# A change to a kernel

A Trainium2 kernel in raw Bass. Each change is traced through the code before it is run; then its result is given, and at the end why.

## The inputs

From the reference program:

~~~python
kernel_name = 'mk_cond_seq_d2_seqx_r8_4e81e3'
~~~

The reference program's inputs, by name, type and shape:

~~~text
x: float32 [2, 512, 144]
cond_1152: float32 [2, 144]
L0_cond_w_adaln: float32 [144, 864]
L0_cond_b_adaln: float32 [864]
L0_cond_w_qkv: float32 [144, 432]
L0_cond_b_qkv: float32 [432]
L0_cond_w_proj: float32 [144, 144]
L0_cond_b_proj: float32 [144]
L0_cond_w_gate: float32 [144, 4]
L0_cond_w1: float32 [4, 144, 576]
L0_cond_b1: float32 [4, 576]
L0_cond_w2: float32 [4, 576, 144]
L0_cond_b2: float32 [4, 144]
L1_cond_w_qkv: float32 [144, 432]
L1_cond_b_qkv: float32 [432]
L1_cond_w_proj: float32 [144, 144]
L1_cond_b_proj: float32 [144]
L1_cond_w_fc1: float32 [144, 576]
L1_cond_b_fc1: float32 [576]
L1_cond_w_fc2: float32 [576, 144]
L1_cond_b_fc2: float32 [144]
L1_cond_w_ada: float32 [144, 864]
L1_cond_b_ada: float32 [864]
~~~

## The kernel

This version passes the check below. Parts that the changes do not touch are left out, as marked.

~~~python
from contextlib import ExitStack
import concourse.bass as bass
from concourse import mybir
F32 = mybir.dt.float32
BF16 = mybir.dt.bfloat16
I32 = mybir.dt.int32
ALU = mybir.AluOpType
ACT = mybir.ActivationFunctionType
AX = mybir.AxisListType
P = 128
B, N, C = 2, 512, 144
NT = N // P
NH, HD = 16, 9
CR = C - P
E, HID = 4, 4 * C
CH = E * HID // P
E2 = E // 2
CHH = CH // 2
CH1 = -(-HID // P)
L = 2
EPS = 1e-6
SCALE = HD ** -0.5
PARTS = 3
PAIRS = PARTS * PARTS * HD
MROW = 96
MPARTS = 2
SROWS = MROW + MPARTS
G = 4
HG = NH // G
UNIT_LEAD = 7
OW = 32
STACK = {0: ((0, 2), (16, 1), (32, 0)), 1: ((49, 1), (65, 0)), 2: ((82, 0),)}
BIAS_ROWS = (48, 81, 98)
ROWS = 99
MASK1, MASK2 = 49, 82
WCOLS = {}
_at = 0
for _name, _n in (("qkv0", 3 * C), ("proj0", C), ("gate", E), ("w1", E * HID),
                  ("qkv1", 3 * C), ("proj1", C), ("fc1", HID)):
    WCOLS[_name] = (_at, _n)
    _at += _n
WN = _at
def schedule():
    s = [("ada", 0, 0), ("lnstat",), ("ln", 0, 0), ("ada", 0, 1), ("ada", 0, 2), ("turn", 0, 0, "a"), ("ln", 0, 1),
         ("qkv", 0, 0), ("turn", 0, 1, "a"), ("qkv", 0, 1)]
    for u in range(UNIT_LEAD):
        s += [("max", 0, u)] + ([("ada", 1, u)] if u < 3 else [])
    for l in range(L):
        n0 = B * l
        after = {(4, 3): [("osplit", l, 0)], (5, 0): [("turn", l, 0, "a")], (5, 1): [("proj", l, 0), ("ln", l, 2)],
                 (6, 3): [("turn", l, 0, "b")]}
        if l == 0:
            after[7, 0] = [("gate", 0)]
        else:
            after[0, 2] = [("turn", l, 1, "a")]
            after[0, 3] = [("qkv", l, 1)]
        for g in range(B * HG):
            for k in range(NT):
                s += [("slot", n0, g, k)] + after.get((g, k), [])
        s += [("tail", n0, 0)]
        if l == 0:
            s += [("fc1", 0, 0, 0, 5), ("tail", n0, 1), ("tail", n0, 2), ("osplit", l, 1), ("fc1", 0, 0, 5, CHH),
                  ("turn", l, 1, "a"), ("fc2", 0, 0, 0), ("proj", l, 1), ("ln", l, 3), ("fc2", 0, 0, 1),
                  ("fc1", 0, 1, 0, CHH), ("turn", l, 1, "b"), ("fc2", 0, 1, 0), ("gate", 1), ("fc2", 0, 1, 1),
                  ("ln", 1, 0), ("fc1", 1, 0, 0, CHH), ("turn", 1, 0, "a"), ("fc2", 1, 0, 0), ("qkv", 1, 0),
                  ("fc2", 1, 0, 1)]
            s += [("fc1", 1, 1, 0, 6), ("max", B, 0), ("fc1", 1, 1, 6, CHH), ("max", B, 1), ("fc2", 1, 1, 0),
                  ("max", B, 2), ("max", B, 3), ("fc2", 1, 1, 1), ("ln", 1, 1), ("max", B, 4), ("max", B, 5),
                  ("max", B, 6)]
        else:
            s += [("mlp1", 0), ("tail", n0, 1), ("tail", n0, 2), ("osplit", l, 1), ("turn", l, 1, "a"),
                  ("proj", l, 1), ("ln", l, 3), ("mlp2", 0), ("turn", l, 1, "b"), ("mlp1", 1), ("mlp2", 1)]
    return s
SCHED = schedule()
def unit_of(stage):
    u = stage[2] if stage[0] == "max" else NT * stage[2] + stage[3] + UNIT_LEAD if stage[0] == "slot" else None
    return u if u is not None and u < B * NH else None
def turns_pair(stage):
    if stage[0] not in ("max", "slot"):
        return None
    u = stage[2] if stage[0] == "max" else NT * stage[2] + stage[3] + UNIT_LEAD
    return (NH * stage[1] + u) // 2 - 1 if u % 2 == 0 and 2 <= u <= B * NH else None
def finishes(stage):
    if stage[0] == "slot" and stage[2]:
        return stage[2] - 1, stage[3]
    if stage[0] == "tail":
        return B * HG - 1, stage[2]
    return None, None
def banks_used(stage):
    kind, s, t = stage[0], 0, 0
    if kind == "ada":
        t = B
    elif kind == "turn":
        t = 2
    elif kind == "qkv":
        t = 3 + NT // 2
    elif kind == "proj":
        s = NT // 2
    elif kind == "gate":
        s = 1
    elif kind == "fc1":
        t = stage[4] - stage[3]
    elif kind == "fc2":
        s = NT
    elif kind == "mlp1":
        t = CH1
    elif kind == "mlp2":
        s = NT
    if kind == "slot":
        t += G
    u = unit_of(stage)
    if u is not None:
        s += NT
    if turns_pair(stage) is not None:
        t += 1
    if finishes(stage)[1] == 2:
        s += 1
    return s, t
S_AT, T_AT = [0], [0]
# ... lines 120 to 123 left out
WHERE = {}
for _i, _stage in enumerate(SCHED):
    WHERE[_stage] = _i
PAIR_STAGE = [i for i, stage in enumerate(SCHED) if turns_pair(stage) is not None]
def pair_turned(pair):
    return T_AT[PAIR_STAGE[pair] + 1]
def tile_used(i):
    _, l, b, buf = SCHED[i]
    if buf == "b":
        return max(j for j, s in enumerate(SCHED)
                   if j > i and (s[:2] == ("fc1", b) if l == 0 else s == ("mlp1", b)))
    return min(j for j, s in enumerate(SCHED) if j > i and s[0] in ("qkv", "proj"))
BACK_STAGE = [i for i, stage in enumerate(SCHED) if finishes(stage)[1] == 2]
def turned_back(gn):
    return S_AT[BACK_STAGE[gn] + 1]
def scores_ended(n):
    n0, b = n - n % B, n % B
    return T_AT[WHERE[("slot", n0, HG * (b + 1) - 1, NT - 1)]] + G
def hidden_parts(e):
    lo, parts = (e % E2) * HID, []
    while lo < (e % E2 + 1) * HID:
        hi = min((lo // P + 1) * P, (e % E2 + 1) * HID)
        parts.append((lo // P, lo % P, lo % P + hi - lo))
        lo = hi
    return parts
def build(nc, t, out):
    ctx = ExitStack()
    with ctx:
        def sb(name, shape, dt=F32):
            return ctx.enter_context(nc.sbuf_tensor(name, shape, dt))
        def sem(name):
            return ctx.enter_context(nc.semaphore(name))
        banks = [ctx.enter_context(nc.psum_tensor(f"bank{i}", [P, 512], F32)) for i in range(8)]
        S_BANKS, T_BANKS, O_BANKS = banks[0:3], banks[3:6], banks[6:8]
        NS, NTB = len(S_BANKS), len(T_BANKS)
        qk_dram = nc.dram_tensor("qk_parts", (B * L, 2, PARTS, HD * NH, N), BF16, kind="Internal").ap()
        ident = sb("ident", [P, P])
        identb = sb("identb", [P, P], BF16)
        ones = sb("ones", [P, P])
        mask1 = sb("mask1", [P, 1])
        mask2 = sb("mask2", [P, 1])
        before = sb("before", [P, E, E])
        wqkv = [sb(f"wqkv{l}", [P, 3 * C]) for l in range(L)]
        wqk = [sb(f"wqk{l}", [P, 2 * C]) for l in range(L)]
        wqk_stk = [sb(f"wqk_stk{l}", [ROWS, 2 * C], BF16) for l in range(L)]
        wproj = [sb(f"wproj{l}", [P, C]) for l in range(L)]
        wgate = sb("wgate", [P, E])
        w1 = sb("w1", [P, E * HID])
        w2 = sb("w2", [P, CH * C])
        wfc1 = sb("wfc1", [P, HID])
        wfc2 = sb("wfc2", [P, CH1, C])
        wstk = sb("wstk", [ROWS, WN], BF16)
        b2bc = sb("b2bc", [P, E, C])
        bfc2 = sb("bfc2", [P, C])
        wada = [w1[:, l * 6 * C:(l + 1) * 6 * C] for l in range(L)]
        wadar = [w2[0:CR + 1, l * 6 * C:(l + 1) * 6 * C] for l in range(L)]
        cT = sb("cT", [P, B])
        cTr = sb("cTr", [CR, B])
        ex = sb("ex", [P, B])
        exr = sb("exr", [CR, B])
        siluB = sb("siluB", [P, B, P])
        siluBr = sb("siluBr", [CR + 1, B, P])
        mod = [sb(f"mod{l}", [P, B, 6, C]) for l in range(L)]
        x = sb("x", [P, B, NT, C])
# ... lines 188 to 190 left out
        oN = [sb(f"oN{b}", [P, NT, C]) for b in range(B)]
# ... lines 192 to 200 left out
        mpart = sb("mpart", [P, 2, MPARTS, 2 * NT], BF16)
# ... lines 202 to 206 left out
        qkf, qkp = [], []
        for place in (prob, prob, prob, big):
            qkf.append(place[:, 0:3 * N].rearrange("p (c n) -> p c n", c=3))
            qkp.append(place[:, 3 * N:3 * N + 9 * N // 2].bitcast(BF16)
                       .rearrange("p (c i n) -> p c i n", c=3, i=PARTS))
        stats = sb("stats", [P, B, NT, 6])
        mv = sb("mv", [P, B, NT, 2])
        var = sb("var", [P, B, NT])
        rs = sb("rs", [P, B, NT])
        nw = sb("nw", [P, B, 2, NT])
        lg = sb("lg", [P, NT, E])
        cmp = sb("cmp", [P, 2, NT, E, E])
        rank = sb("rank", [P, NT, E])
        gmax = sb("gmax", [P, NT])
        gex = sb("gex", [P, NT, E])
        gsum = sb("gsum", [P, NT])
        cw = [sb(f"cw{b}", [P, NT, E]) for b in range(B)]
        y = sb("y", [P, NT, C])
        attn = sb("attn", [P, NT, C])
        ld_x = [sem(f"ld_x{b}") for b in range(B)]
        ld_c = sem("ld_c")
        ld_ada = [sem(f"ld_ada{l}") for l in range(L)]
        ld_qkv = sem("ld_qkv")
        ld_raw = [sem("ld_raw0"), sem("ld_raw1")]
        ld_w = sem("ld_w")
        c_ready = sem("c_ready")
        buf_ready = sem("buf_ready")
        s_full, s_free = sem("s_full"), sem("s_free")
        t_full, t_free = sem("t_full"), sem("t_free")
        silu_exp = sem("silu_exp")
        silu_done = sem("silu_done")
        w_split = sem("w_split")
        w_ready = sem("w_ready")
        pool_step = sem("pool_step")
        nat_ready = sem("nat_ready")
        qk_split = sem("qk_split")
        qk_out = [sem(f"qk_out{n}") for n in range(B * L)]
        qk_in = [sem(f"qk_in{n}") for n in range(B * L)]
        m_first = sem("m_first")
        m_split = sem("m_split")
        m_in = [sem(f"m_in{i}") for i in range(4)]
        p_used = sem("p_used")
        o_copied = sem("o_copied")
        x_ready = sem("x_ready")
        logit_ready = sem("logit_ready")
        gate_exp = sem("gate_exp")
        cw_ready = sem("cw_ready")
        dve_step = sem("dve_step")
        stored = sem("stored")
        block = ctx.enter_context(nc.Block())
        @block.sync
        def _(sp):
            def row(v):
                return v.rearrange("(a n) -> a n", a=1)
            names = (("L0_cond_w_adaln", "L0_cond_b_adaln"), ("L1_cond_w_ada", "L1_cond_b_ada"))
            for b in range(B):
                sp.dma_start(x[:, b], t["x"][b].rearrange("(t p) c -> p t c", p=P)).then_inc(ld_x[b], 16)
            for l, (w, bias) in enumerate(names):
                sp.dma_start(wada[l], t[w][0:P]).then_inc(ld_ada[l], 16)
                sp.dma_start(wadar[l][0:CR], t[w][P:C]).then_inc(ld_ada[l], 16)
                sp.dma_start(wadar[l][CR:CR + 1], row(t[bias])).then_inc(ld_ada[l], 16)
                if l == 0:
                    sp.dma_start(wqkv[0][:, :], t["L0_cond_w_qkv"][0:P]).then_inc(ld_qkv, 16)
            def load_weights():
                sp.wait_ge(t_full, T_AT[WHERE[("ada", 1, 2)] + 1])
                sp.dma_start(wproj[0][:, :], t["L0_cond_w_proj"][0:P]).then_inc(ld_w, 16)
                sp.dma_start(wgate[:, :], t["L0_cond_w_gate"][0:P]).then_inc(ld_w, 16)
                sp.dma_start(w1[:, :].rearrange("c (e h) -> c e h", e=E),
                             t["L0_cond_w1"][:, 0:P, :].rearrange("e c h -> c e h")).then_inc(ld_w, 16)
                w2f = t["L0_cond_w2"].rearrange("e h c -> (e h) c")
                sp.dma_start(w2[:, :].rearrange("p (k c) -> p k c", c=C),
                             w2f.rearrange("(k p) c -> p k c", p=P)).then_inc(ld_w, 16)
                sp.dma_start(wqkv[1][:, :], t["L1_cond_w_qkv"][0:P]).then_inc(ld_w, 16)
                sp.dma_start(wproj[1][:, :], t["L1_cond_w_proj"][0:P]).then_inc(ld_w, 16)
                sp.dma_start(wfc1[:, :], t["L1_cond_w_fc1"][0:P]).then_inc(ld_w, 16)
                full = HID // P
                sp.dma_start(wfc2[:, 0:full, :],
                             t["L1_cond_w_fc2"][0:full * P].rearrange("(k p) c -> p k c", p=P)).then_inc(ld_w, 16)
                sp.dma_start(wfc2[0:HID - full * P, full, :], t["L1_cond_w_fc2"][full * P:HID]).then_inc(ld_w, 16)
                sp.dma_start(b2bc[:, :, :], t["L0_cond_b2"].partition_broadcast(P)).then_inc(ld_w, 16)
                sp.dma_start(bfc2[:, :], t["L1_cond_b_fc2"].partition_broadcast(P)).then_inc(ld_w, 16)
            for i, stage in enumerate(SCHED):
                if stage[0] == "qkv":
                    _, l, b = stage
                    n = B * l + b
                    parts = qk_dram[n]
                    main = (HD - 1) * NH
                    for c, w, r, rows, lo in ((0, 0, 0, main, 0), (1, 1, 0, main, 0),
                                              (2, 0, 0, NH, main), (2, 1, NH, NH, main)):
                        sp.wait_ge(qk_split, 3 * n + c + 1)
                        sp.dma_start(parts[w, :, lo:lo + rows, :].rearrange("i r n -> r i n"),
                                     qkp[n][r:r + rows, c, :, :]).then_inc(qk_out[n], 16)
                    sp.wait_ge(qk_out[n], 4 * 16)
                    if n < B:
                        sp.wait_ge(buf_ready, n + 1)
                    else:
                        sp.wait_ge(t_full, scores_ended(n - B))
                    src = parts[1].rearrange("j (d h) n -> (j d) (h n)", h=NH)
                    sp.dma_start(Ks[b][0:PAIRS, :, :],
                                 src.unsqueeze(0).to_broadcast([PARTS, PARTS * HD, NH * N])).then_inc(qk_in[n], 16)
                    for i_ in range(PARTS):
                        r = HD * PARTS * i_
                        src = parts[0, i_].rearrange("(d h) n -> d (h n)", h=NH)
                        sp.dma_start(Qs[b][r:r + HD * PARTS, :, :],
                                     src.unsqueeze(0).to_broadcast([PARTS, HD, NH * N])).then_inc(qk_in[n], 16)
                if stage == ("ada", 1, 2):
                    load_weights()
                pair = turns_pair(stage)
                if pair is not None:
                    n, h = 2 * pair // NH, 2 * pair % NH
                    sp.wait_ge(t_free, T_AT[i + 1])
                    if n < B:
                        sp.wait_ge(buf_ready, n + 1)
                    else:
                        sp.wait_ge(t_full, scores_ended(n - B))
                    sp.dma_start(Qs[n % B][MROW:SROWS, h:h + 2, :], mT[:, pair % 2, :]).then_inc(m_in[pair % 4], 16)
        @block.gpsimd
        def _(pool):
            G_ = nc.gpsimd
            sources = {"qkv0": ("L0_cond_w_qkv", "L0_cond_b_qkv"), "proj0": ("L0_cond_w_proj", "L0_cond_b_proj"),
                       "gate": ("L0_cond_w_gate", None), "w1": ("L0_cond_w1", "L0_cond_b1"),
                       "qkv1": ("L1_cond_w_qkv", "L1_cond_b_qkv"), "proj1": ("L1_cond_w_proj", "L1_cond_b_proj"),
                       "fc1": ("L1_cond_w_fc1", "L1_cond_b_fc1")}
            def load_raw(name):
                done = ld_raw[name != "qkv0"]
                w, bias = sources[name]
                a, n = WCOLS[name]
                for rows in STACK.values():
                    lo, k = rows[0][0], len(rows)
                    if name == "w1":
                        for e in range(E):
# ... lines 338 to 347 left out
            def link(ins):
                step[0] += 1
                ins.then_inc(pool_step, 1)
                pool.wait_ge(pool_step, step[0])
            def split_weights(a, n):
                raw, stk = wraw[:, a:a + n], wstk[:, a:a + n]
                link(G_.tensor_copy(stk, raw))
                link(G_.tensor_scalar(stk, stk, mask1[0:ROWS, 0:1], 0.0, ALU.mult, ALU.add))
                link(G_.tensor_tensor(raw, raw, stk, ALU.add))
                link(G_.tensor_copy(stk, raw))
                link(G_.tensor_scalar(stk, stk, mask2[0:ROWS, 0:1], 0.0, ALU.mult, ALU.add))
                return G_.tensor_tensor(stk, raw, stk, ALU.add)
# ... lines 360 to 394 left out
        def _(dve):
            V = nc.vector
            step = [0]
            def link(ins):
                step[0] += 1
                ins.then_inc(dve_step, 1)
                dve.wait_ge(dve_step, step[0])
            def take(at):
                dve.wait_ge(s_full, at + 1)
                return S_BANKS[at % NS]
            turn_stages = [i for i, stage in enumerate(SCHED) if stage[0] == "turn"]
            prepared = [0]
            def natural_free():
                if prepared[0]:
                    dve.wait_ge(t_full, T_AT[turn_stages[prepared[0] - 1] + 1])
                prepared[0] += 1
            def split_stack(src):
                col = {part: [r for rows in STACK.values() for r, q in rows if q == part] for part in range(PARTS)}
                at = {part: [stN[:, :, r:r + CR] for r in rows] for part, rows in col.items()}
                yield V.tensor_copy(at[0][0], src)
                V.tensor_copy(at[0][1], at[0][0])
                V.tensor_copy(at[0][2], at[0][0])
                yield V.tensor_tensor(rest[:, :, :], src, at[0][0], ALU.subtract)
                yield V.tensor_copy(at[1][0], rest[:, :, :])
                yield V.tensor_copy(at[1][1], at[1][0])
                V.tensor_tensor(at[2][0], rest[:, :, :], at[1][0], ALU.subtract).then_inc(nat_ready, 1)
            def heads_innermost(l):
                a = WCOLS[f"qkv{l}"][0]
                for src, dst in ((wqkv[l][:, :], wqk[l][:, :]), (wstk[:, a:a + 3 * C], wqk_stk[l][:, :])):
                    for w in range(2):
                        ins = V.tensor_copy(dst[:, w * P:(w + 1) * P].rearrange("p (d h) -> p d h", h=NH),
                                      src[:, w * C:(w + 1) * C].rearrange("p (h d) -> p d h", d=HD)[:, 0:HD - 1, :])
                    ins = V.tensor_copy(dst[:, 2 * P:2 * C], src[:, HD - 1:2 * C:HD])
                ins.then_inc(w_ready, 1)
            def norm_stats(bs):
                for b in range(B)[bs]:
                    for k in range(NT):
                        ins = V.bn_stats(stats[:, b, k, :], x[:, b, k, :])
                yield ins
                for b in range(B)[bs]:
                    for k in range(NT):
                        ins = V.bn_aggr(mv[:, b, k, :], stats[:, b, k, :])
                yield ins
                yield V.tensor_scalar(var[:, bs, :], mv[:, bs, :, 1], EPS, None, ALU.add)
                r, bits = rs[:, bs, :], rs[:, bs, :].bitcast(I32)
                yield V.tensor_single_scalar(bits, var[:, bs, :].bitcast(I32), 1, ALU.arith_shift_right)
                yield V.tensor_scalar(bits, bits, -1.0, float(0x5F3759DF), ALU.mult, ALU.add)
                for _ in range(3):
                    yield V.tensor_tensor(nw[:, bs, 0, :], r, r, ALU.mult)
                    yield V.scalar_tensor_tensor(nw[:, bs, 1, :], nw[:, bs, 0, :], -0.5, var[:, bs, :],
                                                 ALU.mult, ALU.mult)
                    yield V.scalar_tensor_tensor(r, nw[:, bs, 1, :], 1.5, r, ALU.add, ALU.mult)
            def norm_apply(l, b, shift, scale):
                natural_free()
                for k in range(NT):
                    ins = V.scalar_tensor_tensor(hN[:, k, :], x[:, b, k, :], mv[:, b, k, 0:1], mod[l][:, b, scale, :],
                                                 ALU.subtract, ALU.mult)
                yield ins
                for k in range(NT):
                    ins = V.scalar_tensor_tensor(hN[:, k, :], hN[:, k, :], rs[:, b, k:k + 1], mod[l][:, b, shift, :],
                                                 ALU.mult, ALU.add)
                yield ins
                yield from split_stack(hN[:, :, P:C])
            waiting = []
            def advance():
                while waiting:
                    gen, last = waiting[0]
                    if last is not None:
                        dve.wait_ge(dve_step, last)
                    ins = next(gen, None)
                    if ins is not None:
                        step[0] += 1
                        ins.then_inc(dve_step, 1)
                        waiting[0] = (gen, step[0])
                        return
                    waiting.pop(0)
            def finish():
                while waiting:
                    advance()
            def run(gen):
                finish()
                waiting.append((gen, None))
                finish()
            def split_max_first(pair, s_at):
                if pair >= 2:
                    dve.wait_ge(t_full, pair_turned(pair - 2))
                dve.wait_ge(s_free, s_at)
                V.tensor_copy(mpart[:, pair % 2, 0, :], nmax[:, pair % 2, :]).then_inc(m_first, 1)
            def split_max_second(pair):
                dve.wait_ge(m_first, pair + 1)
                V.tensor_tensor(mpart[:, pair % 2, 1, :], nmax[:, pair % 2, :], mpart[:, pair % 2, 0, :],
                                ALU.subtract).then_inc(m_split, 1)
            def gate_rows(l, b, gate, tiles):
                return mod[l][:, b, gate, :].unsqueeze(1).to_broadcast([P, tiles, C])
# ... lines 489 to 492 left out
            for i, stage in enumerate(SCHED):
                kind, s_at = stage[0], S_AT[i]
                if kind == "ada":
                    if stage[1:] == (0, 0):
                        dve.wait_ge(silu_exp, 2)
                        V.tensor_scalar(ex[:, :], ex[:, :], 1.0, None, ALU.add)
                        link(V.tensor_scalar(exr[:, :], exr[:, :], 1.0, None, ALU.add))
# ... lines 500 to 502 left out
                        link(V.tensor_tensor(cTr[:, :], cTr[:, :], exr[:, :], ALU.mult))
                        for b in range(B):
                            V.tensor_scalar(siluB[:, b, :], ones[:, :], cT[:, b:b + 1], None, ALU.mult)
                            ins = V.tensor_scalar(siluBr[0:CR, b, :], ones[0:CR, :], cTr[:, b:b + 1], None, ALU.mult)
                        ins.then_inc(silu_done, 1)
                elif kind == "lnstat":
                    for b in range(B):
                        dve.wait_ge(ld_x[b], 16)
                    run(norm_stats(slice(0, B)))
                elif kind == "ln":
                    _, l, which = stage
                    b = which % B
                    if l == 0 and which < B:
                        dve.wait_ge(t_free, T_AT[WHERE[("ada", 0, 0)] + 1])
                    else:
                        if l == 0:
                            dve.wait_ge(t_free, T_AT[WHERE[("ada", 0, 2)] + 1])
                        waiting.append((norm_stats(slice(b, b + 1)), None))
                    waiting.append((norm_apply(l, b, 3 * (which // B), 3 * (which // B) + 1), None))
                elif kind == "turn":
                    finish()
                    if prepared[0] == 1:
                        dve.wait_ge(ld_qkv, 16)
                        dve.wait_ge(w_split, 1)
                        heads_innermost(0)
                elif kind == "qkv":
                    _, l, b = stage
                    n = B * l + b
                    finish()
                    f, q = qkf[n], qkp[n]
                    made = [0] * 3
                    for part in range(PARTS):
                        for c, rows in ((0, P), (1, P), (2, 2 * NH)):
                            if part == 0:
                                dve.wait_ge(t_free, T_AT[i] + c + 1)
                                ins = V.tensor_tensor(f[0:rows, c, :], f[0:rows, c, :], q[0:rows, c, 0, :], ALU.subtract)
                            else:
                                dve.wait_ge(dve_step, made[c])
                                if part == 1:
                                    ins = V.tensor_copy(q[0:rows, c, 1, :], f[0:rows, c, :])
                                else:
                                    V.tensor_tensor(q[0:rows, c, 2, :], f[0:rows, c, :], q[0:rows, c, 1, :],
                                                    ALU.subtract).then_inc(qk_split, 1)
                                    continue
                            step[0] += 1
                            ins.then_inc(dve_step, 1)
                            made[c] = step[0]
                elif kind == "osplit":
                    _, l, b = stage
                    finish()
                    natural_free()
                    run(split_stack(oN[b][:, :, P:C]))
                elif kind == "proj":
                    _, l, b = stage
                    for k in range(NT // 2):
                        bank = take(s_at + k)
                        V.tensor_tensor(attn[:, 2 * k:2 * k + 2, :], bank[:, 0:2 * C].rearrange("p (t c) -> p t c", t=2),
                                        gate_rows(l, b, 2, 2), ALU.mult).then_inc(s_free, 1)
                    dve.wait_ge(s_free, s_at + NT // 2)
                    link(V.tensor_tensor(x[:, b], x[:, b], attn[:, :, :], ALU.add))
                elif kind == "gate":
                    b = stage[1]
                    bank = take(s_at)
                    V.tensor_copy(lg[:, :, :], bank[:, 0:NT * E].rearrange("p (t e) -> p t e", e=E)).then_inc(s_free, 1)
                    dve.wait_ge(s_free, s_at + 1)
                    me = lg[:, :, :].unsqueeze(3).to_broadcast([P, NT, E, E])
                    other = lg[:, :, :].unsqueeze(2).to_broadcast([P, NT, E, E])
                    V.tensor_tensor(cmp[:, 0], other, me, ALU.is_gt)
                    V.tensor_tensor(cmp[:, 1], other, me, ALU.is_equal)
                    link(V.tensor_reduce(gmax[:, :], lg[:, :, :], AX.X, ALU.max))
                    V.tensor_tensor(lg[:, :, :], lg[:, :, :], gmax[:, :].unsqueeze(2).to_broadcast([P, NT, E]),
                                    ALU.subtract).then_inc(logit_ready, 1)
# ... lines 575 to 577 left out
                    link(V.tensor_reduce(rank[:, :, :], cmp[:, 0], AX.X, ALU.add))
                    dve.wait_ge(gate_exp, b + 1)
                    link(V.scalar_tensor_tensor(gex[:, :, :], rank[:, :, :], 2.0, gex[:, :, :], ALU.is_lt, ALU.mult))
                    link(V.tensor_reduce(gsum[:, :], gex[:, :, :], AX.X, ALU.add))
# ... lines 582 to 584 left out
                elif stage == ("fc1", 0, 1, 0, CHH):
                    dve.wait_ge(ld_w, 16 * 11)
                    dve.wait_ge(w_split, 4)
                    heads_innermost(1)
                elif kind == "fc2":
                    _, b, half, e2 = stage
                    if half == 0 and e2 == 0:
                        dve.wait_ge(cw_ready, b + 1)
                        dve.wait_ge(ld_w, 16 * 11)
                        finish()
                        for e in range(E):
# ... lines 596 to 602 left out
                    e = E2 * half + e2
                    dve.wait_ge(s_free, s_at)
                    for k in range(NT):
                        bank = take(s_at + k)
                        V.scalar_tensor_tensor(y[:, k, :], bank[:, 0:C], cw[b][:, k, e:e + 1], y[:, k, :],
                                               ALU.mult, ALU.add).then_inc(s_free, 1)
                        advance()
                    dve.wait_ge(s_free, S_AT[i + 1])
                    if half and e2:
                        link(V.tensor_tensor(y[:, :, :], y[:, :, :], gate_rows(0, b, 5, NT), ALU.mult))
                        link(V.tensor_tensor(x[:, b], x[:, b], y[:, :, :], ALU.add))
                elif kind == "mlp2":
                    b = stage[1]
                    if b:
                        dve.wait_ge(x_ready, b)
                    for k in range(NT):
                        bank = take(s_at + k)
                        V.tensor_tensor(y[:, k, :], bank[:, 0:C], bfc2[:, :], ALU.add).then_inc(s_free, 1)
                        advance()
                    dve.wait_ge(s_free, S_AT[i + 1])
                    link(V.tensor_tensor(y[:, :, :], y[:, :, :], gate_rows(1, b, 5, NT), ALU.mult))
                    V.tensor_tensor(x[:, b], x[:, b], y[:, :, :], ALU.add).then_inc(x_ready, 1)
                u = unit_of(stage)
                if u is not None:
                    pair, odd = (NH * stage[1] + u) // 2, u % 2
                    half = pair % 2
                    for k in range(NT):
                        bank = take(s_at + k)
                        V.tensor_reduce(nmax[:, half, odd * NT + k:odd * NT + k + 1], bank[:, :], AX.X, ALU.max,
                                        negate=True).then_inc(s_free, 1)
                        if k == 0 and not odd and u:
                            split_max_first(pair - 1, s_at)
# ... lines 635 to 642 left out
                if k == 2:
                    b, hg = g // HG, g % HG
                    at = S_AT[i + 1] - 1
                    o = take(at)[:, :].rearrange("p (t g w) -> p t g w", t=NT, g=G)
                    link(V.reciprocal(rec[:, :, :], o[:, :, :, HD]))
                    dst = oN[b][:, :, hg * G * HD:(hg + 1) * G * HD].rearrange("p t (g d) -> p t g d", d=HD)
                    V.tensor_tensor(dst, o[:, :, :, 0:HD], rec[:, :, :].unsqueeze(3).to_broadcast([P, NT, G, HD]),
                                    ALU.mult).then_inc(s_free, 1)
                    dve.wait_ge(s_free, at + 1)
        @block.scalar
        def _(act):
            A = nc.scalar
            last_use = {}
            def take(at):
                act.wait_ge(t_full, at + 1)
                return T_BANKS[at % NTB]
            act.dma_start(cT[:, :], t["cond_1152"][:, 0:P].rearrange("b c -> c b"),
                          allow_slow_non_contiguous=True).then_inc(ld_c, 16)
            act.dma_start(cTr[:, :], t["cond_1152"][:, P:C].rearrange("b c -> c b"),
                          allow_slow_non_contiguous=True).then_inc(ld_c, 16)
            for i, stage in enumerate(SCHED):
                kind, t_at = stage[0], T_AT[i]
                if kind == "ada":
                    _, l, part = stage
                    if stage[1:] == (0, 0):
                        act.wait_ge(ld_c, 32)
                        A.activation(ex[:, :], cT[:, :], ACT.Exp, scale=-1.0).then_inc(silu_exp, 1)
                        A.activation(exr[:, :], cTr[:, :], ACT.Exp, scale=-1.0).then_inc(silu_exp, 1)
                    for b in range(B):
                        bank = take(t_at + b)
                        for r in range(2):
                            ins = A.activation(mod[l][:, b, 2 * part + r, :], bank[:, r * C:(r + 1) * C], ACT.Copy,
                                               bias=1.0 if 2 * part + r in (1, 4) else 0.0)
                        ins.then_inc(t_free, 1)
                elif kind == "turn":
                    _, l, b, buf = stage
                    key = buf if buf == "a" else (buf, b)
                    if key in last_use:
                        j = last_use[key]
                        if SCHED[j][0] == "proj":
                            act.wait_ge(s_full, S_AT[j + 1])
                        else:
                            act.wait_ge(t_full, T_AT[j + 1])
                    last_use[key] = tile_used(i)
                    bank = take(t_at)
                    A.activation(hT[buf][b][:, :], bank[:, :], ACT.Copy).then_inc(t_free, 1)
                    bank = take(t_at + 1)
                    A.activation(hS[buf][b][:, :], bank[0:ROWS, 0:N // 2].bitcast(BF16), ACT.Copy).then_inc(t_free, 1)
                elif kind == "qkv":
                    _, l, b = stage
                    n = B * l + b
# ... lines 694 to 697 left out
                    if n == B + 1:
                        act.wait_ge(s_full, S_AT[WHERE[("fc2", 1, 1, 1)] + 1])
                    for c, rows in ((0, P), (1, P), (2, 2 * NH)):
                        bank = take(t_at + c)
                        A.activation(qkf[n][0:rows, c, :], bank[0:rows, :], ACT.Copy)
                        A.activation(qkp[n][0:rows, c, 0, :], bank[0:rows, :], ACT.Copy).then_inc(t_free, 1)
                    if n < B:
                        act.wait_ge(buf_ready, n + 1)
                    else:
                        act.wait_ge(p_used, NT * HG * (n - 1))
                    for k in range(NT // 2):
                        bank = take(t_at + 3 + k)
                        A.activation(Va[b][:, 2 * k:2 * k + 2, :, 0:HD],
                                     bank[:, 0:2 * C].rearrange("p (t h d) -> p t h d", t=2, d=HD),
                                     ACT.Copy).then_inc(t_free, 1)
                elif kind == "gate":
                    b = stage[1]
# ... lines 715 to 718 left out
                elif kind in ("fc1", "mlp1"):
# ... lines 720 to 727 left out
                    for c in range(lo, hi):
                        rows = P if kind == "fc1" else min(P, HID - c * P)
                        bank = take(t_at + c - lo)
                        A.activation(hmid[0:rows, c, :], bank[0:rows, :], ACT.Gelu_apprx_tanh).then_inc(t_free, 1)
                if kind == "slot":
                    _, n0, g, k = stage
# ... lines 734 to 736 left out
                    for j in range(G):
                        bank = take(t_at + j)
                        if done >= 2 and j == 0:
                            act.wait_ge(p_used, done - 1)
                        A.activation(probs[:, k % 2, j, :], bank[:, :], ACT.Exp, scale=SCALE).then_inc(t_free, 1)
                pair = turns_pair(stage)
                if pair is not None:
# ... lines 744 to 746 left out
                    A.activation(mT[:, pair % 2, :], bank[0:MPARTS * 2 * NT, 0:P // 2].bitcast(BF16), ACT.Copy)\
                        .then_inc(t_free, 1)
                g, k = finishes(stage)
                if k == 1:
                    gn = HG * stage[1] + g
                    act.wait_ge(p_used, NT * (gn + 1))
                    if gn >= 2:
                        act.wait_ge(s_full, turned_back(gn - 2))
                    A.activation(oT[:, gn % 2, :], O_BANKS[gn % 2][:, :], ACT.Copy).then_inc(o_copied, 1)
            for b in range(B):
                act.wait_ge(x_ready, b + 1)
# ... lines 758 to 760 left out
        def _(pe):
            M = nc.tensor
            turns = [0]
            from_attention = set()
            def fill_s(at):
                if at >= NS:
                    pe.wait_ge(s_free, at - NS + 1)
                return S_BANKS[at % NS]
            def fill_t(at):
                if at >= NTB:
                    pe.wait_ge(t_free, at - NTB + 1)
                return T_BANKS[at % NTB]
            def stacked(name, lo, hi):
                a, _ = WCOLS[name]
                return wstk[:, a + lo:a + hi]
            def second(n0, g, k):
                gn = HG * n0 + g
                b, h0 = g // HG, G * (g % HG)
                if k == 0 and gn >= 2:
                    pe.wait_ge(o_copied, gn - 1)
                pe.wait_ge(t_free, T_AT[WHERE[("slot", n0, g, k)]] + G)
                for j in range(G):
                    ins = M.matmul(O_BANKS[gn % 2][OW * j:OW * (j + 1), :], Va[b][:, k, h0 + j, :],
                                   probs[:, k % 2, j, :], start=(k == 0), stop=(k == NT - 1), skip_group_check=True)
                ins.then_inc(p_used, 1)
            for i, stage in enumerate(SCHED):
                kind, s_at, t_at = stage[0], S_AT[i], T_AT[i]
                if kind == "ada":
                    _, l, part = stage
                    pe.wait_ge(silu_done, 1)
                    pe.wait_ge(ld_ada[l], 48)
                    cols = slice(2 * C * part, 2 * C * (part + 1))
                    for b in range(B):
                        bank = fill_t(t_at + b)
                        M.matmul(bank[:, 0:2 * C], siluB[:, b, :], wada[l][:, cols], start=True, stop=False)
                        M.matmul(bank[:, 0:2 * C], siluBr[:, b, :], wadar[l][:, cols], start=False, stop=True)\
                            .then_inc(t_full, 1)
                elif kind == "turn":
                    _, l, b, buf = stage
                    turns[0] += 1
                    if turns[0] == 1:
                        pe.wait_ge(c_ready, 1)
                    pe.wait_ge(nat_ready, turns[0])
                    src = oN[b] if (l, b, buf) in from_attention else hN
                    from_attention.add((l, b, "a"))
                    bank = fill_t(t_at)
                    for k in range(NT):
                        ins = M.transpose(bank[:, k * P:(k + 1) * P], src[:, k, 0:P], ident[:, :])
                    ins.then_inc(t_full, 1)
                    view = fill_t(t_at + 1)[0:ROWS, 0:N // 2].bitcast(BF16)
                    for k in range(NT):
                        ins = M.transpose(view[:, k * P:(k + 1) * P], stN[:, k, 0:ROWS], identb[:, :])
                    ins.then_inc(t_full, 1)
                elif kind == "qkv":
                    _, l, b = stage
                    h, s = hT["a"][b], hS["a"][b]
                    pe.wait_ge(t_free, t_at)
                    pe.wait_ge(w_ready, 1 + l)
                    pe.wait_ge(*((ld_qkv, 16) if l == 0 else (ld_w, 16 * 11)))
                    name = f"qkv{l}"
                    for c, lo, cols in ((0, 0, P), (1, P, P), (2, 2 * P, 2 * NH)):
                        bank = fill_t(t_at + c)
                        M.matmul(bank[0:cols, :], wqk[l][:, lo:lo + cols], h[:, :], start=True, stop=False)
                        M.matmul(bank[0:cols, :], wqk_stk[l][:, lo:lo + cols], s[:, :],
                                 start=False, stop=True).then_inc(t_full, 1)
                    for k2 in range(NT // 2):
                        bank = fill_t(t_at + 3 + k2)
                        for k in range(2):
# ... lines 829 to 831 left out
                            ins = M.matmul(bank[:, k * C:(k + 1) * C], s[:, at], stacked(name, 2 * C, 3 * C),
                                           start=False, stop=True)
                        ins.then_inc(t_full, 1)
                elif kind == "proj":
                    _, l, b = stage
                    h, s = hT["a"][b], hS["a"][b]
                    pe.wait_ge(t_free, t_at)
                    pe.wait_ge(w_split, 2 if l == 0 else 4)
                    pe.wait_ge(ld_w, 16 * 11)
# ... lines 841 to 848 left out
                elif kind == "gate":
                    b = stage[1]
                    h, s = hT["b"][b], hS["b"][b]
                    pe.wait_ge(t_free, t_at)
                    bank = fill_s(s_at)
                    for k in range(NT):
# ... lines 855 to 859 left out
                elif kind in ("fc1", "mlp1"):
# ... lines 861 to 864 left out
                    pe.wait_ge(w_split, 3 if kind == "fc1" else 4)
                    pe.wait_ge(t_free, T_AT[WHERE[("turn", 0 if kind == "fc1" else 1, b, "b")] + 1])
                    for c in range(first, last):
                        rows = P if kind == "fc1" else min(P, HID - c * P)
# ... lines 869 to 871 left out
                        M.matmul(bank[0:rows, :], stacked(name, lo, lo + rows), s[:, :], start=False, stop=True)\
                            .then_inc(t_full, 1)
                elif kind in ("fc2", "mlp2"):
                    b = stage[1]
                    made = max(j for j in range(i) if SCHED[j][0] == ("fc1" if kind == "fc2" else "mlp1"))
                    pe.wait_ge(t_free, T_AT[made + 1])
                    for e in [stage[3]] if kind == "fc2" else [0]:
                        for k in range(NT):
# ... lines 880 to 894 left out
                for k4 in range(NT):
                    if u is not None:
# ... lines 897 to 901 left out
                        M.matmul(bank[:, :], Qs[b][0:MROW, h_, k4 * P:(k4 + 1) * P], Ks[b][0:MROW, h_, :],
                                 start=True, stop=True).then_inc(s_full, 1)
                    if kind == "slot":
                        _, n0, g, k = stage
# ... lines 906 to 910 left out
                        M.matmul(bank[:, :], Ks[b][0:SROWS, h0 + k4, k * P:(k + 1) * P], Qs[b][0:SROWS, h0 + k4, :],
                                 start=True, stop=True).then_inc(t_full, 1)
                if kind == "slot" and (g or k):
                    second(n0, *((g, k - 1) if k else (g - 1, NT - 1)))
# ... lines 915 to 917 left out
                if pair is not None:
                    pe.wait_ge(m_split, pair + 1)
                    view = fill_t(T_AT[i + 1] - 1)[0:MPARTS * 2 * NT, 0:P // 2].bitcast(BF16)
                    M.transpose(view, mpart[:, pair % 2, :, :].rearrange("p i k -> p (i k)"), identb[:, :])\
                        .then_inc(t_full, 1)
                g, k = finishes(stage)
                if k == 2:
# ... lines 925 to 930 left out
def kernel(**inputs):
# ... lines 932 to 937 left out
    for name, value in inputs.items():
        a = _np.ascontiguousarray(value)
        arrays[f"in_{name}_dram"] = a
        args[name] = nc.dram_tensor(f"in_{name}_dram", a.shape, _mybir.dt.from_np(a.dtype),
                                    kind="ExternalInput").ap()
    out = nc.dram_tensor("out_0_dram", (B, N, C), F32, kind="ExternalOutput").ap()
# ... lines 944 to 947 left out
~~~

## The check

Each version is built for the chip and then run in the instruction-level simulator with its race detector on. The run must end, and the outputs must be finite and agree with the reference within bounds. A version can fail by a data race, a semaphore race, a deadlock, NaN or inf, wrong values, a read of memory that it has not written, or a refusal by the build. The simulator fills memory that was never written with NaN and refuses most reads of bytes that still belong to an earlier tile.

## Change 1, to the kernel above

~~~diff
--- before.py
+++ after.py
@@ -27,7 +27,7 @@
 SROWS = MROW + MPARTS
 G = 4
 HG = NH // G
-UNIT_LEAD = 7
+UNIT_LEAD = 6
 OW = 32
 STACK = {0: ((0, 2), (16, 1), (32, 0)), 1: ((49, 1), (65, 0)), 2: ((82, 0),)}
 BIAS_ROWS = (48, 81, 98)
~~~

### Trace

1. The diff has one hunk: `UNIT_LEAD` goes from 7 to 6. It feeds `schedule()` (`for u in range(UNIT_LEAD)`), `unit_of` and `turns_pair` (`NT * stage[2] + stage[3] + UNIT_LEAD`). Through `banks_used` it shifts `S_AT` and `T_AT`, and through `turns_pair` it shifts `PAIR_STAGE`. Buffers reached are `nmax`, `mpart`, `mT` and rows 96:98 of `Qs`; semaphores are `m_first`, `m_split`, `m_in`, `s_*` and `t_*`. No shape changes.

2. Layer 0 trips. The prologue now emits `("max",0,0)` to `("max",0,5)`, and all three `("ada",1,u)` remain since 3 < 6. Slot (0,0,0) has u = 0+6 = 6, slot (0,0,1) has 7, and a middle slot (0,3,0) has 18. Slot (0,6,1) has 31, and slot (0,6,2) has u = 32, for which `unit_of` gives None. Each unit 0..31 occurs once.

3. Are the maxima early enough for group g? Its heads need pairs 2g and 2g+1, and the second is turned at u = 4g+4, which is slot 4g-2 (formerly 4g-3). For g = 0 it is `("max",0,4)`. The turn still precedes the group's first slot in PE, ACT and SP order, so lookahead shrinks without a cycle on the printed lines.

4. Parity: pairs are now turned at k = 0 and 2, so a pair turn meets `finishes(stage)[1] == 2`. Do two users collide on a bank? The pair takes `T_AT[i + 1] - 1`, a T bank. The turn-back takes `S_AT[i + 1] - 1`, an S bank. They are separate counters and separate banks, so this place holds.

5. Layer 1 trips. The l == 0 branch of `schedule()` lists the second layer's lead by hand: `("max", B, 0)` through `("max", B, 6)`, seven units. Slot (2,0,0) now has u = 0+6 = 6. Is unit 6 done twice? Yes. `("max",2,6)` and `("slot",2,0,0)` both return 6 from `unit_of`, and `turns_pair` gives (32+6)//2-1 = 18 for both.

6. Counts up to `("max",2,6)`: pairs 0..15 come from layer 0, then 16, 17 and 18 from u = 2, 4 and 6. After it `m_first` = 19 and `m_split` = 19, and PE has met `pe.wait_ge(m_split, pair + 1)` at 19 and transposed `mpart[:, 0]`.

7. Slot (2,0,0) on DVE: u = 6 is even, so after the k = 0 reduce `split_max_first(pair - 1, s_at)` runs again for pair 18. It writes `mpart[:, 0, 0, :]`, and `split_max_second`, whose call is in a partly omitted place, is the writer of `mpart[:, 0, 1, :]`.
Can this rewrite hit PE's first transpose? The k = 0 reduce took `s_full` from a PE matmul issued after that transpose. The Trainium skill's TensorE page says matmuls complete in program order, so this direction is ordered.

8. Slot (2,0,0) on PE: the second transpose of pair 18 again waits `m_split` >= 19, but the value is already 19 from the first pass. Does another wait order it behind the second DVE write? The unit's fourth matmul uses S index s_at+3, and `fill_s` waits `s_free` >= s_at+1, which is only the k = 0 reduce. The `mpart` copy follows that reduce. `fill_t` waits on ACT's `t_free`, which carries nothing of the copy. `second` does not run at g = k = 0. So PE's read of `mpart[:, 0]` and DVE's rewrite of it are unordered. The Trainium skill's overview names unsynchronised engines touching the same memory as a hazard.

9. Does it mend afterwards? The second pass leaves `m_split` = 20. Pair 19, turned at slot (2,0,2), waits for 20, met before DVE has split pair 19. From there PE can transpose `mpart[:, 1]` while it still holds pair 17. `PAIR_STAGE` also has one extra entry, so `pair_turned(19)` points to slot (2,0,0) instead of (2,0,2).

10. Remaining place: SP starts pair 18's copy into `Qs[0][96:98, 4:6]` twice, so `m_in[2]` gets 16 too many. The PE waits on it are omitted. A wait met by the earlier copy would not cover the later one. This bites at group 1, after slot (2,0,0).

11. Weighing: layer 0 traces clean. The first fault is in slot (2,0,0), where the repeated pair 18 leaves DVE's `mpart` write and PE's transpose unordered on every schedule. Rewritten values there are equal, so wrong numbers or a semaphore complaint over `m_in` would come later. The forecast is a data race on `mpart`.

Verdict before the run: it fails with a data race (chance of passing: 4 in 100).

### Result

The version failed with a data race.

~~~text
RaceCondition: Single-core race (core 0)
READ(mpart) without proper synchronization with prior op WRITE(mpart) which is DVE instruction #555, but this READ is only synchronized with DVE instructions through #552.
Prior Instruction I-1395 : DVE TensorCopy wait:S[s_free]>=202 out=[dt.bfloat16@mpart_set:[[32, 128], [1, 8]]] in=[dt.float32@nmax_set:[[16, 128], [1, 8]]]  update:S[m_first]++1
Current Instruction I-1399 : DVE TensorTensor wait:S[m_first]>=19 out=[dt.bfloat16@mpart_set+8:[[32, 128], [1, 8]]] in=[dt.float32@nmax_set:[[16, 128], [1, 8]], dt.bfloat16@mpart_set:[[32, 128], [1, 8]]] op=AluOpType.subtract  update:S[m_split]++1
~~~

## Trying a fix

Step 5 found the fault: `("max", B, 6)` repeats pair 18. Step 6's count of 19 already satisfies I-1399's `m_first` wait, so DVE's subtract reads `mpart` unordered after I-1395, instruction #555, being synchronized only through #552. The hand-written lead must end at unit 5.

~~~diff
--- before.py
+++ after.py
@@ -66,6 +66,5 @@
                   ("fc2", 1, 0, 1)]
             s += [("fc1", 1, 1, 0, 6), ("max", B, 0), ("fc1", 1, 1, 6, CHH), ("max", B, 1), ("fc2", 1, 1, 0),
-                  ("max", B, 2), ("max", B, 3), ("fc2", 1, 1, 1), ("ln", 1, 1), ("max", B, 4), ("max", B, 5),
-                  ("max", B, 6)]
+                  ("max", B, 2), ("max", B, 3), ("fc2", 1, 1, 1), ("ln", 1, 1), ("max", B, 4), ("max", B, 5)]
         else:
             s += [("mlp1", 0), ("tail", n0, 1), ("tail", n0, 2), ("osplit", l, 1), ("turn", l, 1, "a"),
~~~

Layer 1 then has units 0 to 5 before its slots and unit 6 in slot (2,0,0), so every pair is split and turned once and `m_first`, `m_split`, `m_in` and `PAIR_STAGE` agree again. The remaining risk is the new parity: pair turns share k = 2 with the turn-back, and the last pair moves to slot (6,2), whose DVE lines are partly omitted. The printed order of all engines holds there, so a pass is expected. Chance of passing: 88 in 100.

The patched version passed the check.

The run confirms that one `("max", B, 6)` fewer closes the race and that the new parity, with the pair turn and the turn-back both at k = 2, passes; the patched version was not run on a chip. The patch cures the fault, adds no wait and keeps `UNIT_LEAD` at 6. The list is still not tied to the constant. Nor is `if u < 3`, which would drop `ada` stages for a lead below 3.

## Why change 1 failed

The rule comes from the code: a wait for `pair + 1` on a counting semaphore names one split only while every pair is split once. Before the change slot (2,0,0) computed u = 7, one past the seven hand-listed units, so no pair came twice.

On a chip (not run), the VectorE page says a same-engine read after write can be stale without a semaphore, but that one intervening op removes this, and here the k = 1 reduce stands between the two. Even if stale, the reported pair would read equal old values. But `m_first` and `m_split` stay one ahead, so pair 19's waits pass early. Whether outputs change is unclear, since a uniformly wrong maximum largely cancels in softmax.

The trace in hindsight. The forecast of a data race on `mpart` was right. Step 5 decided it: unit 6 and pair 18 come twice.

Step 11 is false on which pair comes first: "leaves DVE's `mpart` write and PE's transpose unordered" as "The first fault". The reported pair is DVE against DVE. Step 6 counted `m_first` as 19, but only `m_split` was then followed. The PE pair of step 8 follows from the printed waits, but part of PE's code in that stage is left out; the run stopped before showing it.

The effects in steps 9 and 10 were not run, and the waits on `m_in` are left out. The patched version has none of these repeats, since unit 6 runs once.

To carry over. When a lead constant changes, check that every hand-written list still has that many entries; if a stage repeats, test every counted wait in it, same-engine ones included, against an increment already made.
